# A change to a kernel

A Trainium2 kernel in raw Bass. Each change is traced through the code before it is run; then its result is given, and at the end why.

## The inputs

From the reference program:

~~~python
kernel_name = 'mk_audio_tower_d1_tok_audfeat2048_r4_dc79f2'
~~~

The reference program's inputs, by name, type and shape:

~~~text
x: float32 [32, 256, 512]
L0_tok_Wqkv: float32 [1536, 512]
L0_tok_b_qkv: float32 [1536]
L0_tok_Wout: float32 [512, 512]
L0_tok_b_out: float32 [512]
L0_attn_Wq: float32 [512, 512]
L0_attn_bq: float32 [512]
L0_attn_Wkv: float32 [512, 256]
L0_attn_bkv: float32 [256]
L0_attn_Wo: float32 [512, 512]
L0_attn_bo: float32 [512]
L0_ffn_router_w: float32 [8, 512]
L0_ffn_w1: float32 [8, 512, 256]
L0_ffn_w2: float32 [8, 512, 256]
L0_ffn_w3: float32 [8, 256, 512]
~~~

## The kernel

This version passes the check below. Parts that the changes do not touch are left out, as marked.

~~~python
import numpy as np
import concourse.bass as bass
from concourse import mybir
from contextlib import ExitStack
F32, F32R, BF16, U32 = mybir.dt.float32, mybir.dt.float32r, mybir.dt.bfloat16, mybir.dt.uint32
ACT, ALU, AX = mybir.ActivationFunctionType, mybir.AluOpType, mybir.AxisListType
P = 128
D = 512
KT = D // P
NH, HD = 16, 32
NG = 4
SEG = 64
T = 32 * P
NTILE = T // P
PAIR = 2 * P
NPAIR = NTILE // 2
SCALE = 1.0 / float(np.sqrt(HD))
EPS = 1e-5
NE = 8
# ... lines 20 to 22 left out
XROW = D + 1 + NE
CAP = T + P
SPARE = NBLOCK - 2 * T // P
NSLOT = NE * CAP + SPARE * P
PICKS = 11
DIRECT = 27
W = KT * 3 * D
# ... lines 30 to 43 stand in the diff
        bqk_sb = sb("bqk_sb", [P, 8])
        bv_sb = sb("bv_sb", [P, D])
        bout_sb = sb("bout_sb", [P, D])
        x_raw = sb("x_raw", [P, KT, PAIR])
        x_hi = sb("x_hi", [P, KT, PAIR], F32R)
        x_lo = sb("x_lo", [P, KT, PAIR], F32R)
# ... lines 50 to 59 left out
        h1 = h1_out
        last_probs_T = sb("last_probs_T", [P, 8, P])
        chunk_raw, chunk_hi, chunk_lo = chunk_parts
        consts_in, zeroed, scaled_bias = sem("consts_in"), sem("zeroed"), sem("scaled_bias")
        w_in = [sem(f"w_in{c}") for c in range(5)]
        early_in = sem("early_in")
        wb_in = [sem(f"wb_in{c}") for c in range(3)]
        wb_hi_done, wb_split = sem("wb_hi_done"), sem("wb_split")
        w_hi_done, w_split = sem("w_hi_done"), sem("w_split")
        x_in, x_hi_done, x_split = sem("x_in"), sem("x_hi_done"), sem("x_split")
        qk_full, q_taken, k_taken = sem("qk_full"), sem("q_taken"), sem("k_taken")
# ... lines 71 to 74 left out
        pv_full, y_hi_done, y_lo_done = sem("pv_full"), sem("y_hi_done"), sem("y_lo_done")
        out_full, h1_done = sem("out_full"), sem("h1_done")
        next_h1_in = sem("next_h1_in")
        pool_held = pe_held = held
# ... lines 79 to 86 left out
        def _(sp):
# ... lines 88 to 100 left out
            def store_b(p, a):
# ... lines 102 to 105 left out
                sp.dma_start(h1b_dram[bass.ds((2 * p + a) * P, P), :], h1b[a][:]).then_inc(h1b_stored[a], 16)
# ... lines 107 to 111 left out
            for c in range(3):
                sp.dma_start(wb_parts[c][0], wb[c]).then_inc(wb_in[c], 16)
# ... lines 114 to 128 stand in the diff
                store(p, 0)
# ... lines 130 to 141 stand in the diff
                pool.tensor_copy(x_hi[:], x_raw[:]).then_inc(x_hi_done, 1)
                pool.wait_ge(x_hi_done, p + 1)
                pool.tensor_tensor(x_lo[:], x_raw[:], x_hi[:].bitcast(F32), ALU.subtract).then_inc(x_split, 1)
            def add_bo(p):
                for a in range(2):
                    pool.wait_ge(h1_done, 2 * p + a + 1)
                    if not isinstance(p, int) or p > 0:
                        pool.wait_ge(h1b_stored[a], 16 * p)
                    pool.sem_inc(pool_held, 1)
                    pool.tensor_tensor(h1b[a][:], h1[a][:], bo_sb[:], ALU.add).then_inc(h1b_done, 1)
            def load_chunk(c):
                pool.dma_start(chunk_raw, chunks[bass.ds(c, 1)].rearrange("o p n -> (o p) n")).then_inc(chunk_in, 16)
# ... lines 154 to 172 left out
            for c in range(2):
# ... lines 174 to 177 left out
                pool.tensor_tensor(lo, raw, hi.bitcast(F32), ALU.subtract).then_inc(wb_split, 1)
# ... lines 179 to 184 left out
            for p in range(2, 6):
                prepare(p, 3 * (p - 2), 3)
# ... lines 187 to 192 stand in the diff
        @block.scalar
        def _(act):
            for c in range(5):
                act.wait_ge(w_in[c], 16)
                nc.scalar.copy(his[c], stage[c]).then_inc(w_hi_done, 1)
            act.wait_ge(scaled_bias, 1)
            act.wait_ge(zeroed, 3)
            def take_qk(p):
                for i in range(2):
                    act.wait_ge(qk_full, 4 * p + i + 1)
                    for ft in (2 * i, 2 * i + 1):
# ... lines 204 to 209 stand in the diff
                        for h in range(4):
                            r = slice(HD * h, HD * h + HD)
                            src = bank[2 + i][r, (ft % 2) * PAIR:(ft % 2 + 1) * PAIR]
                            last = nc.scalar.activation(k_blk[r, :, ft, h % 2, :], src.rearrange("p (s k) -> p s k", s=4),
                                                        ACT.Identity, bias=bqk_sb[r, 4 + ft:5 + ft])
                    last.then_inc(k_taken, 1)
# ... lines 216 to 221 left out
            def y_high(p, a):
                act.wait_ge(pv_full, 2 * p + a + 1)
                nc.scalar.copy(y_hi[a][:].rearrange("p k t -> p (k t)"), bank[5][:]).then_inc(y_hi_done, 1)
            def iteration(p, new, old):
                if new:
                    take_qk(p)
                if old:
                    y_high(p - 1, 0)
                if new:
                    exps(p, 0, 0)
                if old:
                    y_high(p - 1, 1)
                if new:
                    exps(p, 0, 1)
# ... lines 236 to 244 stand in the diff
                nc.scalar.copy(last_probs_T[:, 4 * i:4 * i + 4, :].rearrange("p h q -> p (h q)"), bank[i][:]).then_inc(last_taken, 1)
            act.wait_ge(pv_full, 2 * last + 2)
            nc.scalar.copy(y_hi[1][:].rearrange("p k t -> p (k t)"), bank[2][:]).then_inc(y_hi_done, 1)
        @block.vector
        def _(dve):
            nc.vector.memset(v_blk[0][:], 0.0).then_inc(zeroed, 1)
            nc.vector.memset(v_blk[1][:], 0.0).then_inc(zeroed, 1)
# ... lines 252 to 254 left out
            nc.vector.tensor_tensor(x_lo[:], x_raw[:], x_hi[:].bitcast(F32), ALU.subtract).then_inc(x_split, 1)
# ... lines 256 to 278 left out
            def scale_half(p, a, i):
                n = 4 * p + 2 * a + i + 1
                hs = slice(8 * i, 8 * i + 8)
                dve.wait_ge(exp_done, n)
                nc.vector.reciprocal(recip[a][:, hs], sums[a][:, hs]).then_inc(recip_done, 1)
                dve.wait_ge(recip_done, n)
                nc.vector.tensor_tensor(probs[a][:, hs, :], probs[a][:, hs, :],
                                        recip[a][:, hs].unsqueeze(2).to_broadcast([P, 8, SEG]), ALU.mult).then_inc(probs_scaled, 1)
            def scale_probs(p, a):
                for i in range(2):
                    scale_half(p, a, i)
# ... lines 290 to 308 left out
            def iteration(p, new, old, first_old=False):
                if old:
                    scale_probs(p - 1, 0)
                    take_probs_T(p - 1, 0)
                    scale_probs(p - 1, 1)
                if new:
                    take_v(p, 0, old)
                if old:
                    y_low(p - 1, 0)
                    take_probs_T(p - 1, 1)
                if new:
                    maxima(p, 0)
                    maxima(p, 1)
                if new:
                    take_v(p, 1, old)
                if old:
                    y_low(p - 1, 1)
                if old:
                    take_out(p - 1, 0, first_old)
                    take_out(p - 1, 1, first_old)
            iteration(0, True, False)
            iteration(1, True, True, True)
# ... lines 331 to 337 stand in the diff
            y_low(last - 1, 0)
# ... lines 339 to 348 left out
            scale_half(last, 1, 0)
            y_low(last, 0)
            scale_half(last, 1, 1)
            take_out(last, 0, False)
            dve.wait_ge(y_hi_done, 2 * last + 2)
# ... lines 354 to 359 stand in the diff
        def _(pe):
            def project_qk(p, first):
                pe.wait_ge(x_split, p + 1)
                for i in range(4):
# ... lines 364 to 367 left out
                    for half in range(2):
                        e = (2 * i + half) * P
                        dst = bank[i][:, half * PAIR:(half + 1) * PAIR]
                        n = 0
                        for kt in range(KT):
                            for w, x in ((w_hi, x_hi), (w_hi, x_lo), (w_lo, x_hi)):
# ... lines 374 to 379 stand in the diff
                if not first:
                    pe.wait_ge(h1_done, 2 * (p - 1) + a - 1) if not isinstance(p, int) or p > 1 else None
                n = 0
                for kt in range(KT):
                    for x, w in ((x_hi, w_hi), (x_hi, w_lo), (x_lo, w_hi)):
                        last = nc.tensor.matmul(bank[6 + a][:], x[:, kt, a * P:(a + 1) * P], w[:, kt, 2 * D:3 * D],
                                                start=n == 0, stop=n == 3 * KT - 1)
                        n += 1
                last.then_inc(v_full, 1)
# ... lines 389 to 394 stand in the diff
                        last = nc.tensor.transpose(bank[4 + i][:, (hp % 4) * P:(hp % 4 + 1) * P],
                                                   probs[a][:, 2 * hp:2 * hp + 2, :].rearrange("p h k -> p (h k)"), ident[:])
                    last.then_inc(pT_full, 1)
            def scores(p, a):
                pe.wait_ge(q_taken, 2 * (p + 1))
                pe.wait_ge(k_taken, 2 * (p + 1))
                pe.sem_inc(pe_held, 1)
# ... lines 402 to 431 left out
            def iteration(p, new, old, first_old=False):
                if new:
                    project_qk(p, not old)
                if old:
                    transpose_probs(p - 1, 0, first_old)
                if new:
                    project_v(p, 0, not old)
                if old:
                    weigh_values(p - 1, 0, bank[5], probs_T, pT_taken, 4 * (p - 1) + 2)
                if new:
                    project_v(p, 1, not old)
                if old:
                    transpose_probs(p - 1, 1, first_old)
                if new:
                    scores(p, 0)
                    scores(p, 1)
                if old:
                    weigh_values(p - 1, 1, bank[5], probs_T, pT_taken, 4 * (p - 1) + 4)
                    project_out(p - 1, 0, new)
                    project_out(p - 1, 1, new)
# ... lines 452 to 459 stand in the diff
                    t = nc.tensor.transpose(bank[i][:, (hp % 4) * P:(hp % 4 + 1) * P],
                                            probs[1][:, 2 * hp:2 * hp + 2, :].rearrange("p h k -> p (h k)"), ident[:])
                t.then_inc(pT_full, 1)
            last = NPAIR - 1
# ... lines 464 to 473 stand in the diff
         "top": [sb(f"top{k}", [P, 4]) for k in range(2)], "hit": sb("hit", [P, 4, NE]), "hit_m8": sb("hit_m8", [P, 4, NE]),
# ... lines 475 to 479 left out
    for n in ("prepared", "logits_taken", "picked", "gap_done", "chosen_done", "exp_gap_done", "ranked", "slot_steps", "ranks_taken", "w0_done", "weight_steps",
              "weighed", "xn2_stored", "pads_in"):
        r[n] = ctx.enter_context(nc.semaphore("r_" + n))
    r["held"] = held
    for n in ("xrow_in", "scattered"):
        r[n] = [ctx.enter_context(nc.semaphore(f"r_{n}{i}")) for i in range(4)]
# ... lines 486 to 568 left out
    pe.sem_inc(r["held"], 1)
    nc.tensor.matmul(ranks[:, 0:(n + 1) * NE], r["before_16"][:], r["chosen"][:, js.start:5].rearrange("p j e -> p (j e)"), start=True, stop=False)
    for j in range(n):
        last = nc.tensor.matmul(ranks[:, (j + 1) * NE:(n + 1) * NE], r["ones"][:], r["chosen"][:, js.start + j].unsqueeze(1).to_broadcast([P, n - j, NE]),
                                start=False, stop=j == n - 1)
# ... lines 574 to 580 left out
    nc.vector.tensor_tensor(r["base"][:], r["base"][:], ranks[:, n * NE:(n + 1) * NE], ALU.add).then_inc(r["ranks_taken"], 1)
# ... lines 582 to 599 left out
        pool.sem_inc(r["held"], 1)
    pool.tensor_copy(slots_of(r, c)[:, js], r["slot_f"][:, js])
    pool.wait_ge(r["w0_done"], c + 1)
    pool.sem_inc(r["held"], 1)
# ... lines 604 to 609 left out
def scatter_rows(pool, r, xs_dram, c, j, landed):
    row = rows_of(c).start + j - places(c).start
    pool.wait_ge(r["weighed"], c + 1)
    pool.sem_inc(r["held"], 1)
    if landed is not None:
        pool.wait_ge(r["xrow_in"][j], landed)
        pool.sem_inc(r["held"], 1)
    for k in range(2):
        pool.indirect_dma_start(xs_dram, bass.IndirectOffsetOnAxis(slots_of(r, c)[:, j, k:k + 1], 0), r["xrows"][:, row], None).then_inc(r["scattered"][j], 16)
def load_rows(sp, r, xn_dram, t, j, sent):
    sp.wait_ge(r["xn2_stored"], 16 * (t + 1))
    sp.sem_inc(r["held"], 1)
    if sent is not None:
        sp.wait_ge(r["scattered"][j], sent)
        sp.sem_inc(r["held"], 1)
    sp.dma_start(r["xrows"][:, j, 0:D], xn_dram[bass.ds(t * P, P), :]).then_inc(r["xrow_in"][j], 16)
# ... lines 626 to 632 stand in the diff
        sem = lambda name: ctx.enter_context(nc.semaphore("b_" + name))
        bank = [ctx.enter_context(nc.psum_tensor(f"b_bank{i}", [P, 512], F32)) for i in range(8)]
        (_, wq_hi, wq_lo), (_, wkv_hi, wkv_lo), (wo_stage, _, _) = wb_parts
        wo_hi, wo_lo = sb("wo_hi", [P, KT, D], F32R), sb("wo_lo", [P, KT, D], F32R)
# ... lines 637 to 647 stand in the diff
        neg_max, sums, recip = sb("neg_max", [P, NH]), sb("sums", [P, NH]), sb("recip", [P, NH])
        probs = sb("probs", [P, NG, 4, P])
        probs_T = sb("probs_T", [P, NG, 4 * P])
        recip_d, recip_T = sb("recip_d", [P, 4, NG, HD]), sb("recip_T", [P, 4 * P])
        y, y_hi, y_lo = sb("y", [P, 4 * P]), sb("y_hi", [P, 4, P], F32R), sb("y_lo", [P, 4, P], F32R)
        resid, h2 = h1b
        stats2, mv2, var2, rstd2 = sb("stats2", [P, 6]), sb("mv2", [P, 2]), sb("var2", [P, 1]), sb("rstd2", [P, 1])
# ... lines 655 to 668 stand in the diff
        s_full, max_done, exp_done = sem("s_full"), sem("max_done"), sem("exp_done")
        recip_done, spread, rT_full, rT_taken = (sem(n) for n in ("recip_done", "spread", "rT_full", "rT_taken"))
        pT_full, pT_taken, pv_full = sem("pT_full"), sem("pT_taken"), sem("pv_full")
        y_done, y_hi_done, y_lo_done, wo_full = sem("y_done"), sem("y_hi_done"), sem("y_lo_done"), sem("wo_full")
# ... lines 673 to 677 left out
        known = lambda t: isinstance(t, int)
        block = ctx.enter_context(nc.Block(no_gpsimd_drain=True))
        @block.sync
        def _(sp):
            def load_h1(t):
                sp.wait_ge(xn1_done, t)
                sp.dma_start(h1, h1_dram[bass.ds(t * P, P), :]).then_inc(h1_in, 16)
            def load_residual(t):
                if not known(t) or t > 0:
                    sp.wait_ge(h2_done, t)
                sp.dma_start(resid[:], h1b_dram[bass.ds(t * P, P), :]).then_inc(resid_in, 16)
            def store_h2(t):
                sp.wait_ge(h2_done, t + 1)
                sp.dma_start(h2_dram[bass.ds(t * P, P), :], h2[:]).then_inc(h2_stored, 16)
            def store_xn2(t):
                sp.wait_ge(xn2_done, t + 1)
                sp.dma_start(xn_dram[bass.ds(t * P, P), :], xn2[:]).then_inc(xn2_stored, 16)
# ... lines 695 to 701 stand in the diff
            sp.dma_start(*w3_load).then_inc(consts_in, 16)
            load_h1(2)
            load_h1(3)
            def iteration(t, more_h1):
                store_h2(t - 2)
                load_residual(t - 1)
                if more_h1:
                    load_h1(t + 2)
                if not known(t) or t - 2 < DIRECT:
                    store_xn2(t - 2)
# ... lines 712 to 735 left out
            sp.wait_ge(kv_full, NTILE)
            for e, half in ((2, 1), (3, 0), (3, 1)):
                load_half(sp, halves, halves_dram, halves_in, e, half)
            sp.wait_ge(h2_stored, 16 * NTILE)
            sp.wait_ge(xn2_stored, 16 * DIRECT)
            sp.wait_ge(tables_in, 16 * len(tables))
            sp.wait_ge(consts_in, 16 * (2 + SPARE))
# ... lines 743 to 750 stand in the diff
            def rotate(t):
                pool.wait_ge(k_taken, t + 1)
                half = HD // 2
                for a, b in ((0, half), (half, 0)):
                    last = pool.tensor_tensor(rope_s[:, :, a:a + half], qk[:, :, b:b + half],
                                              sin_sb[:, a:a + half].unsqueeze(1).to_broadcast([P, NH + NG, half]), ALU.mult)
                last.then_inc(sin_done, 1)
            def spread_recip(t):
                pool.wait_ge(recip_done, t + 1)
                pool.sem_inc(pool_held, 1)
                pool.tensor_copy(recip_d[:].rearrange("p j g d -> p g j d"),
                                 recip[:].rearrange("p (g j) -> p g j", j=4).unsqueeze(3).to_broadcast([P, NG, 4, HD])).then_inc(spread, 1)
            def move_v(t):
# ... lines 764 to 766 left out
                pool.sem_inc(pool_held, 1)
                pool.tensor_copy(v[:], v_next[:]).then_inc(v_moved, 1)
            def iteration(i, new, mid, late, next_norm):
                if next_norm:
                    rstd(i + 1, var1, rstd1, var1_done, rstd1_done)
                if new:
                    rotate(i)
                if mid:
                    spread_recip(i - 1)
                if late:
# ... lines 777 to 783 stand in the diff
            pool.memset(r["ones"][:], 1.0).then_inc(r["prepared"], 1)
            pool.memset(r["chosen"][:, 4], 0.0).then_inc(r["prepared"], 1)
            pool.tensor_copy(r["before_16"][:], small["before"][:]).then_inc(r["prepared"], 1)
            pool.tensor_copy(r["base"][:], small["slot_base"][:]).then_inc(r["prepared"], 1)
# ... lines 788 to 822 left out
        def _(act):
# ... lines 824 to 826 left out
            def xT_high(t):
                act.wait_ge(xT_full, t + 1)
                nc.scalar.copy(xT_hi[:].rearrange("p k t -> p (k t)"), bank[4][:]).then_inc(xT_hi_done, 1)
# ... lines 830 to 863 left out
            def iteration(i, new, mid, routed, next_norm):
                if routed:
                    take_xn2_T(i - 3)
                if mid:
                    exps(i - 1, (3,))
                if new:
                    take_v(i)
                if mid:
                    take_probs_T(i - 1)
                    take_recip_T(i - 1)
                if new:
                    take_qT_kT(i)
                if next_norm:
                    xT_high(i + 1)
                if routed:
                    take_logits(i - 3)
                if mid:
# ... lines 881 to 887 stand in the diff
            with act.Fori(3, 8) as i:
                iteration(i, True, True, True, True)
            exp_of_gap(nc, act, r, 0)
            with act.Fori(8, 12) as i:
                iteration(i, True, True, True, True)
            with act.Fori(3, 7) as u:
# ... lines 894 to 903 left out
            exp_of_gap(nc, act, r, 7)
# ... lines 905 to 911 stand in the diff
                dve.sem_inc(dve_held, 1)
                nc.vector.bn_aggr(mv[:], stats[:]).then_inc(mv_done, 1)
                dve.wait_ge(mv_done, t + 1)
                dve.sem_inc(dve_held, 1)
                nc.vector.tensor_scalar_add(var[:], mv[:, 1:2], EPS).then_inc(var_done, 1)
            def norm(t, out, src, mv, rstd, rstd_done, done):
                dve.wait_ge(rstd_done, t + 1)
                nc.vector.tensor_scalar(out[:], src, mv[:, 0:1], rstd[:], ALU.subtract, ALU.mult).then_inc(done, 1)
            def stats_of_h1(t):
                if not known(t) or t > 0:
                    dve.wait_ge(h1_in, 16 * t)
                norm_stats(t, h1, stats1, mv1, var1, stats1_done, mv1_done, var1_done)
            def norm_h1(t):
                norm(t, xn1, h1, mv1, rstd1, rstd1_done, xn1_done)
            def xT_low(t):
                dve.wait_ge(xT_hi_done, t + 1)
                nc.vector.tensor_tensor(xT_lo[:].rearrange("p k t -> p (k t)"), bank[4][:],
                                        xT_hi[:].rearrange("p k t -> p (k t)").bitcast(F32), ALU.subtract).then_inc(xT_lo_done, 1)
# ... lines 930 to 932 left out
            def take_k(t):
                dve.wait_ge(kv_full, t + 1)
                nc.vector.tensor_tensor(qk[:, NH:, :].rearrange("p h d -> p (h d)"), bank[5][:, 0:P], bk_sb[:], ALU.add).then_inc(k_taken, 1)
                dve.wait_ge(k_taken, t + 1)
                nc.vector.tensor_tensor(rope_c[:], qk[:], cos_sb[:].unsqueeze(1).to_broadcast([P, NH + NG, HD]), ALU.mult).then_inc(cos_done, 1)
# ... lines 938 to 966 left out
            def norm_h2(t):
                if not known(t) or 0 < t < DIRECT:
                    dve.wait_ge(xn2_stored, 16 * t)
                out = r["xrows"][:, t - DIRECT + 4, 0:D] if known(t) and t >= DIRECT else xn2
                norm(t, out, h2[:], mv2, rstd2, rstd2_done, xn2_done)
            def take_parts(t):
                dve.wait_ge(parts_full, t + 1)
                nc.vector.tensor_copy(parts[:], bank[5][:, PAIR:PAIR + P]).then_inc(parts_taken, 1)
            m8 = small["expert_m8"]
# ... lines 976 to 986 stand in the diff
                if second is not None:
                    largest(nc, dve, r, logits, second, 1)
# ... lines 989 to 1015 left out
                if next_norm:
                    xT_low(i + 1)
                if new:
                    maxima(i)
                if mid:
# ... lines 1021 to 1032 stand in the diff
            for i in range(4, 6):
                iteration(i, True, True, True, True, True)
# ... lines 1035 to 1055 left out
        def _(pe):
# ... lines 1057 to 1064 left out
            def transpose_x(t):
                pe.wait_ge(xn1_done, t + 1)
                if not known(t) or t > 1:
                    pe.wait_ge(rT_taken, t - 1)
                elif t == 1:
                    pe.wait_ge(q_taken, 1)
                for kt in range(KT):
                    last = nc.tensor.transpose(bank[4][:, kt * P:(kt + 1) * P], xn1[:, kt * P:(kt + 1) * P], ident[:])
                last.then_inc(xT_full, 1)
# ... lines 1074 to 1166 left out
            def add_parts(t, new):
# ... lines 1168 to 1170 left out
                else:
                    pe.wait_ge(h2_done, min(t + 2, NTILE))
# ... lines 1173 to 1179 stand in the diff
                if late:
                    project_out(i - 2)
                if routed:
                    route(i - 3, new)
                if mid:
                    transpose_probs(i - 1)
                    transpose_recip(i - 1, new)
                if new:
                    transpose_qk(i)
                if mid:
                    weigh_values(i - 1)
                if next_norm:
                    transpose_x(i + 1)
                if new:
                    mask(i)
                if routed:
# ... lines 1196 to 1202 stand in the diff
            iteration(3, True, True, True, True, True)
            def count(i, c):
                pe.wait_ge(logits_taken, i - 3)
                rank(nc, pe, r, bank[6][:, PAIR:], c)
            with pe.Fori(4, 8) as i:
# ... lines 1208 to 1226 left out
def routed_experts(nc, logits, r, halves_dram, halves, halves_in, w3, small, xn_dram, xs_dram, pads, out_dram):
    ctx = ExitStack()
    with ctx:
        sb = lambda name, shape, dt=F32: ctx.enter_context(nc.sbuf_tensor("d_" + name, shape, dt, side="right"))
        sem = lambda name: ctx.enter_context(nc.semaphore("d_" + name))
        bank = [ctx.enter_context(nc.psum_tensor(f"d_bank{i}", [P, 512], F32)) for i in range(8)]
        ident, expert_m8, up_to, slot_base, tok, col, block_at, others_all = (small[n] for n in ("ident", "expert_m8", "up_to", "slot_base", "tok", "col", "block_at", "others_all"))
# ... lines 1234 to 1253 left out
        pool_held = sp_held = r["held"]
# ... lines 1255 to 1263 left out
        def write_pads(engine, experts):
            engine.wait_ge(pads_known, 1)
            for e in experts:
                at = engine.value_load(pads_at[0:1, e:e + 1], min_val=0, max_val=NE * CAP - P)
                engine.dma_start(xs_dram[bass.ds(at, P), :], pads[2 * P:3 * P, :]).then_inc(r["pads_in"], 16)
        @block.sync
        def _(sp):
            write_pads(sp, range(3))
            sp.wait_ge(rows_known, 1)
            at = [sp.value_load(rows_at[0:1, b:b + 1], min_val=0, max_val=NSLOT - P) for b in range(4)]
# ... lines 1274 to 1286 left out
        def _(act):
            exp_of_gap(nc, act, r, 8)
            write_pads(act, range(3, NE))
            def load_block(b, slot):
                at = act.value_load(rows_at[0:1, bass.ds(b, 1)], min_val=0, max_val=NSLOT - P)
# ... lines 1292 to 1305 left out
            def iteration(b, k, up, down, nxt, more):
                if down:
                    take_hidden(b - 1)
                if up:
                    gate_of(b, k % 2)
                if nxt:
                    take_x(b + 1)
                if more:
                    load_block(b + 3, (k + 3) % 4)
# ... lines 1315 to 1324 left out
        def _(pool):
# ... lines 1326 to 1360 left out
        def _(dve):
# ... lines 1362 to 1374 left out
            V.tensor_copy(pads_at[:], r["base"][0:1, :]).then_inc(pads_known, 1)
            step(V.tensor_tensor(count[:], r["base"][:], slot_base[:], ALU.subtract))
# ... lines 1377 to 1408 left out
            def iteration(b, k, up, down, nxt):
                if up:
                    hidden_of(b, k % 2)
                if nxt:
                    x_low(b + 1)
                if down:
                    weigh(b - 1, (k + 1) % 2, (k + 3) % 4)
# ... lines 1416 to 1426 left out
        def _(pe):
            rank(nc, pe, r, bank[1], 8)
            pe.wait_ge(experts_known, 1)
            def transpose_x(b, slot):
                pe.wait_ge(xg_in[slot], 4 * (b - slot) + 16)
                if not isinstance(b, int) or b > 0:
                    pe.wait_ge(xg_T_taken, b)
                for kt in range(KT):
                    last = nc.tensor.transpose(bank[0][:, kt * P:(kt + 1) * P], xg[slot][:, kt * P:(kt + 1) * P], ident[:])
                last.then_inc(xg_T_full, 1)
            def expert_of(b):
                return pe.value_load(expert[0:1, bass.ds(b, 1)], min_val=0, max_val=NE - 1)
            def up(b, par, e):
# ... lines 1440 to 1444 left out
                for kt in range(KT):
                    w_hi, w_lo = (halves_flat[:, bass.ds(e * (2 * EXP12) + half * EXP12 + kt * D, D)].bitcast(F32R) for half in range(2))
# ... lines 1447 to 1462 left out
            def iteration(b, k, is_up, is_down, nxt, e_before=None):
                e = expert_of(b) if is_up else None
                if is_down:
                    transpose_hidden(b - 1, (k + 1) % 2)
                if is_up:
                    up(b, k % 2, e)
                if nxt:
                    transpose_x(b + 1, (k + 1) % 4)
                if is_down:
                    down(b - 1, (k + 1) % 2, e_before)
                return e
# ... lines 1474 to 1510 left out
SMALL = {"ident": [P, P], "mask": [P, 4, P], "part_sum": [P, NE], "cos": [P, HD], "sin": [P, HD], "bq": [P, D], "bk": [P, P], "bv_col": [P, 1], "bo": [P, D], "router": [P, KT, HD]}
TABLES = {"before": [P, P], "expert_m8": [P, NE], "expert_id": [P, NE], "up_to": [P, NE, NE], "slot_base": [P, NE], "tok": [P, NTILE],
          "col": [P, NBLOCK], "block_at": [P, NBLOCK], "others_all": [P, NBLOCK]}
def build(nc, a, out):
    h1_dram = nc.dram_tensor("h1_dram", (T, D), F32).ap()
    h1b_dram = nc.dram_tensor("h1b_dram", (T, D), F32).ap()
    xn_dram = nc.dram_tensor("xn_dram", (T, D), F32).ap()
    xs_dram = nc.dram_tensor("xs_dram", (NSLOT, XROW), F32).ap()
    with ExitStack() as ctx:
        base = (nc.sbuf_base + 31) // 32 * 32
        arena = ctx.enter_context(nc.sbuf_tensor("weights_arena", [P, 4 * W], F32))
        small = {n: ctx.enter_context(nc.sbuf_tensor("small_" + n, shape, F32, side="right")) for n, shape in {"ident": [P, P], **TABLES}.items()}
# ... lines 1523 to 1525 left out
        wb_parts = [
# ... lines 1527 to 1530 left out
        wa_parts = (in_arena(raw, 3 * D), over_arena("wqkv_hi", 0, 3 * D)[:], over_arena("wqkv_lo", W, 3 * D)[:])
        spare = raw + KT * (2 * D + PAIR)
        assert spare + 2 * D <= 3 * W
        chunk_parts = (arena[:, spare:spare + D], nc.alloc_sbuf_tensor_at("chunk_hi", [P, D], F32R, offset=base + 4 * (spare + D))[:])
        halves_dram = nc.dram_tensor("halves_dram", (2, NTILE, P, D), F32).ap()
        w3 = arena[:, 0:NE * EXP3]
        halves = nc.alloc_sbuf_tensor_at("halves", [P, NE, 2, EXP12], F32, offset=base + 4 * NE * EXP3)[:]
        assert NE * EXP3 + 3 * D <= 2 * W and NE * (EXP3 + 2 * EXP12) * 4 <= nc.sbuf_usable_end - base
        loads = lambda names: [(small[n][:], a[n]) for n in names]
        attention_ctx = ExitStack()
        small.update({n: attention_ctx.enter_context(nc.sbuf_tensor("small_" + n, shape, F32)) for n, shape in SMALL.items() if n != "ident"})
        h1_out = [attention_ctx.enter_context(nc.sbuf_tensor(f"h1_out{i}", [P, D], F32)) for i in range(2)]
        next_h1 = attention_ctx.enter_context(nc.sbuf_tensor("next_h1", [P, D], F32))[:]
        held = ctx.enter_context(nc.semaphore("held"))
# ... lines 1545 to 1557 stand in the diff
def laid_out(x, L0_tok_Wqkv, L0_tok_b_qkv, L0_tok_Wout, L0_tok_b_out, L0_attn_Wq, L0_attn_bq, L0_attn_Wkv, L0_attn_bkv,
             L0_attn_Wo, L0_attn_bo, L0_ffn_router_w, L0_ffn_w1, L0_ffn_w2, L0_ffn_w3):
    c = np.ascontiguousarray
    by_rows = lambda w: c(np.asarray(w).reshape(KT, P, -1).transpose(1, 0, 2))
    repeated = lambda b: c(np.broadcast_to(np.asarray(b), (P, b.shape[0])))
# ... lines 1563 to 1567 left out
    w12 = np.concatenate([np.asarray(L0_ffn_w1), np.asarray(L0_ffn_w2)], axis=2)
# ... lines 1569 to 1596 left out
~~~

## The check

Each version is built for the chip and then run in the instruction-level simulator with its race detector on. The run must end, and the outputs must be finite and agree with the reference within bounds. A version can fail by a data race, a semaphore race, a deadlock, NaN or inf, wrong values, a read of memory that it has not written, or a refusal by the build. The simulator fills memory that was never written with NaN and refuses most reads of bytes that still belong to an earlier tile.

## Change 1, to the kernel above

~~~diff
--- before.py
+++ after.py
@@ -30,14 +30,16 @@
 EXP12 = KT * D
 EXP3 = 2 * D
 def dilated_attention(nc, x_pairs, wqkv, bqk, bv, wout, bout, bo_sb, h1_dram, h1b_dram, h1_stored, h1b_stored, h1_out, h1b, next_h1, wa_parts, ident, early_loads, wb, wb_parts,
-                      chunks, chunk_parts, halves_dram, held):
+                      chunks, chunk_parts, halves_dram, held, tile0, bq_sb):
     ctx = ExitStack()
     with ctx:
         sb = lambda name, shape, dt=F32: ctx.enter_context(nc.sbuf_tensor("a_" + name, shape, dt))
         sem = lambda name: ctx.enter_context(nc.semaphore("a_" + name))
         bank = [ctx.enter_context(nc.psum_tensor(f"a_bank{i}", [P, 512], F32)) for i in range(8)]
         w_stage, w_hi, w_lo = wa_parts
-        wo_stage = sb("wo_stage", [P, KT, D])
+        wo_stage = tile0["wo_stage"]
+        (_, wq_hi, wq_lo), (_, wkv_hi, wkv_lo), _ = wb_parts
+        xT_hi, xT_lo, qk = tile0["xT_hi"], tile0["xT_lo"], tile0["qk"]
         wo_hi = sb("wo_hi", [P, KT, D], F32R)
         wo_lo = sb("wo_lo", [P, KT, D], F32R)
         bqk_raw = sb("bqk_raw", [P, 8])
@@ -114,15 +116,17 @@
             load(2)
             store(0, 0)
             store(0, 1)
+            sp.wait_ge(h1_stored[0], 16)
+            sp.dma_start(next_h1, h1_dram[0:P, :]).then_inc(next_h1_in, 16)
             with sp.Fori(2, NPAIR - 1) as p:
                 load(p + 1)
                 store_b(p - 2, 0)
                 store_b(p - 2, 1)
                 store(p - 1, 0)
                 store(p - 1, 1)
-            for a in range(2):
-                sp.wait_ge(h1_stored[a], 16 * (NPAIR - 2))
-            sp.dma_start(next_h1, h1_dram[0:P, :]).then_inc(next_h1_in, 16)
+            sp.wait_ge(h1_stored[1], 16)
+            sp.wait_ge(tile0["xn1_done"], 1)
+            sp.dma_start(next_h1, h1_dram[P:2 * P, :]).then_inc(tile0["h1_in"], 16)
             for p in (NPAIR - 2, NPAIR - 1):
                 store_b(p - 1, 0)
                 store_b(p - 1, 1)
@@ -130,12 +134,12 @@
                 store(p, 1)
             store_b(NPAIR - 1, 0)
             store_b(NPAIR - 1, 1)
-            sp.wait_ge(next_h1_in, 16)
             sp.wait_ge(early_in, 16 * len(early_loads))
             sp.wait_ge(wb_in[2], 16)
         @block.gpsimd
         def _(pool):
             pool.memset(k_blk[:], 0.0).then_inc(zeroed, 1)
+            pool.memset(tile0["minus_half"][:], -0.5).then_inc(tile0["zeroed"], 1)
             def split(p):
                 pool.wait_ge(x_in, 16 * (p + 1))
                 pool.sem_inc(pool_held, 1)
@@ -187,6 +191,10 @@
             with pool.Fori(6, NPAIR - 1) as p:
                 prepare(p, 2 * p, 2)
             prepare(NPAIR - 1, 2 * (NPAIR - 1), 1)
+            pool.wait_ge(tile0["zeroed"], 1)
+            pool.wait_ge(tile0["var1_done"], 1)
+            pool.sem_inc(pool_held, 1)
+            pool.tensor_tensor(tile0["rstd1"][:], tile0["var1"][:], tile0["minus_half"][:], ALU.pow).then_inc(tile0["rstd1_done"], 1)
             add_bo(NPAIR - 2)
             split_chunk(NTILE - 1, False)
             pool.wait_ge(chunk_stored, 2 * 16 * NTILE)
@@ -204,6 +212,9 @@
                         last = nc.scalar.activation(q_T[:, ft, :], bank[i][:, (ft % 2) * PAIR:(ft % 2 + 1) * PAIR],
                                                     ACT.Identity, bias=bqk_sb[:, ft:ft + 1], scale=SCALE)
                     last.then_inc(q_taken, 1)
+                if isinstance(p, int) and p == NPAIR - 1:
+                    act.wait_ge(tile0["xT_full"], 1)
+                    nc.scalar.copy(xT_hi[:].rearrange("p k t -> p (k t)"), bank[4][:]).then_inc(tile0["xT_hi_done"], 1)
                 for i in range(2):
                     act.wait_ge(qk_full, 4 * p + i + 3)
                     for ft in (2 * i, 2 * i + 1):
@@ -236,9 +247,10 @@
                     exps(p, 1, 0)
                     exps(p, 1, 1)
             iteration(0, True, False)
-            with act.Fori(1, NPAIR) as p:
+            with act.Fori(1, NPAIR - 1) as p:
                 iteration(p, True, True)
             last = NPAIR - 1
+            iteration(last, True, True)
             y_high(last, 0)
             for i in range(2):
                 act.wait_ge(pT_full, 4 * last + 3 + i)
@@ -331,7 +343,19 @@
             with dve.Fori(2, NPAIR - 1) as p:
                 iteration(p, True, True)
             last = NPAIR - 1
-            scale_probs(last - 1, 0)
+            dve.wait_ge(next_h1_in, 16)
+            nc.vector.bn_stats(tile0["stats1"][:], next_h1).then_inc(tile0["stats1_done"], 1)
+            dve.wait_ge(tile0["stats1_done"], 1)
+            nc.vector.bn_aggr(tile0["mv1"][:], tile0["stats1"][:]).then_inc(tile0["mv1_done"], 1)
+            dve.wait_ge(tile0["mv1_done"], 1)
+            nc.vector.tensor_scalar_add(tile0["var1"][:], tile0["mv1"][:, 1:2], EPS).then_inc(tile0["var1_done"], 1)
+            scale_half(last - 1, 0, 0)
+            dve.wait_ge(tile0["rstd1_done"], 1)
+            nc.vector.tensor_scalar(tile0["xn1"][:], next_h1, tile0["mv1"][:, 0:1], tile0["rstd1"][:], ALU.subtract, ALU.mult).then_inc(tile0["xn1_done"], 1)
+            scale_half(last - 1, 0, 1)
+            dve.wait_ge(tile0["xT_hi_done"], 1)
+            nc.vector.tensor_tensor(xT_lo[:].rearrange("p k t -> p (k t)"), bank[4][:],
+                                    xT_hi[:].rearrange("p k t -> p (k t)").bitcast(F32), ALU.subtract).then_inc(tile0["xT_lo_done"], 1)
             take_probs_T(last - 1, 0)
             scale_probs(last - 1, 1)
             take_v(last, 0, True)
@@ -354,6 +378,9 @@
             nc.vector.tensor_tensor(y_lo[1][:].rearrange("p k t -> p (k t)"), bank[2][:],
                                     y_hi[1][:].rearrange("p k t -> p (k t)").bitcast(F32), ALU.subtract).then_inc(y_lo_done, 1)
             add_bo(last, 0)
+            dve.wait_ge(tile0["q_full"], 1)
+            dve.wait_ge(early_in, 16 * len(early_loads))
+            nc.vector.tensor_tensor(qk[:, 0:NH, :].rearrange("p h d -> p (h d)"), bank[4][:], bq_sb[:], ALU.add).then_inc(tile0["q_taken"], 1)
             take_out(last, 1, False)
             add_bo(last, 1)
         @block.tensor
@@ -374,6 +401,12 @@
                                 last = nc.tensor.matmul(dst, w[:, kt, e:e + P], x[:, kt, :], start=n == 0, stop=n == 3 * KT - 1)
                                 n += 1
                     last.then_inc(qk_full, 1)
+                    if i == 1 and isinstance(p, int) and p == NPAIR - 1:
+                        pe.wait_ge(tile0["xn1_done"], 1)
+                        pe.wait_ge(y_lo_done, 2 * p - 2)
+                        for kt in range(KT):
+                            t = nc.tensor.transpose(bank[4][:, kt * P:(kt + 1) * P], tile0["xn1"][:, kt * P:(kt + 1) * P], ident[:])
+                        t.then_inc(tile0["xT_full"], 1)
             def project_v(p, a, first):
                 if first:
                     pe.wait_ge(w_split, 4)
@@ -389,6 +422,8 @@
             def transpose_probs(p, a, peeled):
                 if not peeled or a:
                     pe.wait_ge(y_lo_done, 2 * p + a)
+                if isinstance(p, int) and p == NPAIR - 2 and a == 0:
+                    pe.wait_ge(tile0["xT_lo_done"], 1)
                 for i in range(2):
                     pe.wait_ge(probs_scaled, 4 * p + 2 * a + i + 1)
                     for hp in range(4 * i, 4 * i + 4):
@@ -452,8 +487,14 @@
             iteration(0, True, False)
             pe.wait_ge(early_in, 16 * len(early_loads))
             iteration(1, True, True, True)
-            with pe.Fori(2, NPAIR) as p:
+            with pe.Fori(2, NPAIR - 1) as p:
                 iteration(p, True, True)
+            iteration(NPAIR - 1, True, True)
+            def project_first(dst, w_hi, w_lo, products):
+                for n in products:
+                    x, w = ((xT_hi, w_hi), (xT_hi, w_lo), (xT_lo, w_hi))[n % 3]
+                    m = nc.tensor.matmul(dst, x[:, n // 3], w[:, n // 3], start=n == 0, stop=n == 3 * KT - 1)
+                return m
             def transpose_last(i):
                 pe.wait_ge(probs_scaled, 4 * last + 3 + i)
                 for hp in range(4 * i, 4 * i + 4):
@@ -464,10 +505,15 @@
             transpose_probs(last, 0, False)
             weigh_values(last, 0, bank[5], probs_T, pT_taken, 4 * last + 2)
             transpose_last(0)
+            pe.wait_ge(wb_split, 2)
+            project_first(bank[4][:], wq_hi, wq_lo, range(0, 4))
             project_out(last, 0, False)
             transpose_last(1)
+            project_first(bank[4][:], wq_hi, wq_lo, range(4, 7))
             weigh_values(last, 1, bank[2], last_probs_T, last_taken, 2)
+            project_first(bank[4][:], wq_hi, wq_lo, range(7, 12)).then_inc(tile0["q_full"], 1)
             project_out(last, 1, False)
+            project_first(bank[5][:, 0:PAIR], wkv_hi, wkv_lo, range(12)).then_inc(tile0["kv_full"], 1)
 def routing_state(nc, ctx, held):
     sb = lambda name, shape, dt=F32: ctx.enter_context(nc.sbuf_tensor("r_" + name, shape, dt, side="right"))
     r = {"before_16": sb("before_16", [P, P], BF16), "ones": sb("ones", [P, P], BF16), "base": sb("base", [P, NE]),
@@ -626,7 +672,18 @@
 def load_half(engine, halves, halves_dram, halves_in, e, half):
     engine.dma_start(halves[:, e, half].rearrange("p (k n) -> p k n", k=KT),
                      halves_dram[half, e * KT:(e + 1) * KT].rearrange("k p n -> p k n")).then_inc(halves_in[e], 16)
-def causal_attention(nc, h1_dram, h1b_dram, h1, h1_stored, h1b_stored, h1b, wb_parts, small, h2_dram, xn_dram, logits, tables, w3_load, r, xs_dram, pads, halves, halves_dram, halves_in):
+def first_tile_state(nc, ctx):
+    base = (nc.sbuf_base + 31) // 32 * 32
+    wo_stage = ctx.enter_context(nc.sbuf_tensor("wo_stage", [P, KT, D], F32))
+    at = lambda name, shape, dt, words: nc.alloc_sbuf_tensor_at(name, shape, dt, offset=base + 4 * words)
+    sb = lambda name, shape: ctx.enter_context(nc.sbuf_tensor("b_" + name, shape, F32))
+    f = {"wo_stage": wo_stage, "xT_hi": at("b_xT_hi", [P, KT, P], F32R, 0), "xT_lo": at("b_xT_lo", [P, KT, P], F32R, D), "qk": at("b_qk", [P, NH + NG, HD], F32, 2 * D),
+         "stats1": sb("stats1", [P, 6]), "mv1": sb("mv1", [P, 2]), "var1": sb("var1", [P, 1]), "rstd1": sb("rstd1", [P, 1]), "minus_half": sb("minus_half", [P, 1]),
+         "xn1": sb("xn1", [P, D])}
+    for n in ("zeroed", "h1_in", "stats1_done", "mv1_done", "var1_done", "rstd1_done", "xn1_done", "xT_full", "xT_hi_done", "xT_lo_done", "q_full", "kv_full", "q_taken"):
+        f[n] = ctx.enter_context(nc.semaphore("b_" + n))
+    return f
+def causal_attention(nc, tile0, h1_dram, h1b_dram, h1, h1_stored, h1b_stored, h1b, wb_parts, small, h2_dram, xn_dram, logits, tables, w3_load, r, xs_dram, pads, halves, halves_dram, halves_in):
     ctx = ExitStack()
     with ctx:
         sb = lambda name, shape, dt=F32: ctx.enter_context(nc.sbuf_tensor("b_" + name, shape, dt))
@@ -637,11 +694,7 @@
         ident, mask_f, cos_sb, sin_sb, bq_sb, bk_sb, bv_sb, router_sb, part_sum = (small[n] for n in ("ident", "mask", "cos", "sin", "bq", "bk", "bv_col", "router", "part_sum"))
         ident_16 = sb("ident_16", [P, P], BF16)
         mask_16 = sb("mask_16", [P, 4, P], BF16)
-        minus_half = sb("minus_half", [P, 1])
-        stats1, mv1, var1, rstd1 = sb("stats1", [P, 6]), sb("mv1", [P, 2]), sb("var1", [P, 1]), sb("rstd1", [P, 1])
-        xn1 = sb("xn1", [P, D])
-        xT_hi, xT_lo = sb("xT_hi", [P, KT, P], F32R), sb("xT_lo", [P, KT, P], F32R)
-        qk = sb("qk", [P, NH + NG, HD])
+        minus_half, stats1, mv1, var1, rstd1, xn1, xT_hi, xT_lo, qk = (tile0[n] for n in ("minus_half", "stats1", "mv1", "var1", "rstd1", "xn1", "xT_hi", "xT_lo", "qk"))
         v_next, v = sb("v_next", [P, NG * HD]), sb("v", [P, NG * HD])
         rope_c, rope_s, rot = (sb(n, [P, NH + NG, HD]) for n in ("rope_c", "rope_s", "rot"))
         qT, kT = sb("qT", [P, 4, P]), sb("kT", [P, P])
@@ -655,14 +708,14 @@
         xn2 = sb("xn2", [P, D])
         xn2_T = sb("xn2_T", [P, KT, P])
         parts = sb("parts", [P, P])
-        zeroed, consts_16 = sem("zeroed"), sem("consts_16")
+        consts_16 = sem("consts_16")
         tables_in, consts_in = sem("tables_in"), r["pads_in"]
         w_hi_done, w_split = sem("w_hi_done"), sem("w_split")
-        h1_in, resid_in = sem("h1_in"), sem("resid_in")
-        stats1_done, mv1_done, var1_done, rstd1_done, xn1_done = (sem(n) for n in ("stats1_done", "mv1_done", "var1_done", "rstd1_done", "xn1_done"))
+        h1_in, resid_in = tile0["h1_in"], sem("resid_in")
+        stats1_done, mv1_done, var1_done, rstd1_done, xn1_done = (tile0[n] for n in ("stats1_done", "mv1_done", "var1_done", "rstd1_done", "xn1_done"))
         stats2_done, mv2_done, var2_done, rstd2_done, xn2_done = (sem(n) for n in ("stats2_done", "mv2_done", "var2_done", "rstd2_done", "xn2_done"))
-        xT_full, xT_hi_done, xT_lo_done = sem("xT_full"), sem("xT_hi_done"), sem("xT_lo_done")
-        q_full, kv_full, q_taken, k_taken = sem("q_full"), sem("kv_full"), sem("q_taken"), sem("k_taken")
+        xT_full, xT_hi_done, xT_lo_done = tile0["xT_full"], tile0["xT_hi_done"], tile0["xT_lo_done"]
+        q_full, kv_full, q_taken, k_taken = tile0["q_full"], tile0["kv_full"], tile0["q_taken"], sem("k_taken")
         v_taken, v_moved = sem("v_taken"), sem("v_moved")
         cos_done, sin_done, rope_done = sem("cos_done"), sem("sin_done"), sem("rope_done")
         qT_full, kT_full, qT_taken, kT_taken = sem("qT_full"), sem("kT_full"), sem("qT_taken"), sem("kT_taken")
@@ -695,7 +748,6 @@
             for a in range(2):
                 sp.wait_ge(h1_stored[a], 16 * NPAIR)
                 sp.wait_ge(h1b_stored[a], 16 * NPAIR)
-            load_h1(1)
             load_residual(0)
             for dst, src in tables:
                 sp.dma_start(dst, src).then_inc(tables_in, 16)
@@ -743,8 +795,6 @@
             sp.wait_ge(resid_in, 16 * NTILE)
         @block.gpsimd
         def _(pool):
-            pool.memset(minus_half[:], -0.5).then_inc(zeroed, 1)
-            pool.wait_ge(zeroed, 1)
             def rstd(t, var, out, var_done, done):
                 pool.wait_ge(var_done, t + 1)
                 pool.tensor_tensor(out[:], var[:], minus_half[:], ALU.pow).then_inc(done, 1)
@@ -777,7 +827,6 @@
                     rstd(i - 2, var2, rstd2, var2_done, rstd2_done)
                 if new:
                     move_v(i)
-            rstd(0, var1, rstd1, var1_done, rstd1_done)
             iteration(0, True, False, False, True)
             iteration(1, True, True, False, True)
             pool.wait_ge(tables_in, 16 * len(tables))
@@ -881,7 +930,6 @@
                     y_high(i - 1)
                 if new:
                     exps(i, (0, 1, 2))
-            xT_high(0)
             iteration(0, True, False, False, True)
             iteration(1, True, True, False, True)
             iteration(2, True, True, False, True)
@@ -905,7 +953,6 @@
             iteration(NTILE + 2, False, False, True, False)
         @block.vector
         def _(dve):
-            dve.wait_ge(zeroed, 1)
             def norm_stats(t, src, stats, mv, var, stats_done, mv_done, var_done):
                 nc.vector.bn_stats(stats[:], src).then_inc(stats_done, 1)
                 dve.wait_ge(stats_done, t + 1)
@@ -976,11 +1023,13 @@
             def iteration(i, new, mid, late, routed, next_norm, ranked=None, weighed=None, first=None, second=None):
                 if ranked is not None:
                     take_ranks(nc, dve, r, bank[0 if known(i) and i > NTILE else 6][:, PAIR:], ranked)
-                if new:
+                if known(i) and i == 0:
+                    take_k(i)
+                elif new:
                     take_q(i)
                 if next_norm:
                     stats_of_h1(i + 1)
-                if new:
+                if new and not (known(i) and i == 0):
                     take_k(i)
                 if first is not None:
                     largest(nc, dve, r, logits, first, 0)
@@ -1021,12 +1070,9 @@
                     y_low(i - 1)
                 if late:
                     norm_h2(i - 2)
-            stats_of_h1(0)
-            norm_h1(0)
-            xT_low(0)
+            iteration(0, True, False, False, False, True)
             dve.wait_ge(w_hi_done, 1)
             nc.vector.tensor_tensor(wo_lo[:], wo_stage, wo_hi[:].bitcast(F32), ALU.subtract).then_inc(w_split, 1)
-            iteration(0, True, False, False, False, True)
             iteration(1, True, True, False, False, True)
             iteration(2, True, True, True, False, True)
             iteration(3, True, True, True, True, True)
@@ -1173,7 +1219,7 @@
                     pe.wait_ge(logits_taken, t)
                 nc.tensor.matmul(bank[6][:, P:P + NE], parts[:], part_sum[:], start=True, stop=True).then_inc(logits_full, 1)
             def iteration(i, new, mid, late, routed, next_norm):
-                if new:
+                if new and not (known(i) and i == 0):
                     project(i)
                 if routed:
                     transpose_xn2(i - 3)
@@ -1196,7 +1242,6 @@
                     add_parts(i - 3, new)
                 if new:
                     scores(i)
-            transpose_x(0)
             iteration(0, True, False, False, False, True)
             iteration(1, True, True, False, False, True)
             iteration(2, True, True, True, False, True)
@@ -1545,13 +1590,14 @@
         h1b_out = [attention_ctx.enter_context(nc.sbuf_tensor(f"h1b_out{i}", [P, D], F32)) for i in range(2)]
         h1_stored = [ctx.enter_context(nc.semaphore(f"h1_stored{i}")) for i in range(2)]
         h1b_stored = [ctx.enter_context(nc.semaphore(f"h1b_stored{i}")) for i in range(2)]
+        tile0 = first_tile_state(nc, attention_ctx)
         with nc.sbuf_tensor("chunk_lo", [P, D], F32R) as chunk_lo:
             dilated_attention(nc, a["x_pairs"], a["wqkv"], a["bqk"], a["bv"], a["wout"], a["bout"], small["bo"], h1_dram, h1b_dram, h1_stored, h1b_stored, h1_out, h1b_out, next_h1,
-                              wa_parts, small["ident"], loads(SMALL), (a["wq"], a["wkv"], a["wo"]), wb_parts, a["w12"], chunk_parts + (chunk_lo[:],), halves_dram, held)
+                              wa_parts, small["ident"], loads(SMALL), (a["wq"], a["wkv"], a["wo"]), wb_parts, a["w12"], chunk_parts + (chunk_lo[:],), halves_dram, held, tile0, small["bq"])
         logits = ctx.enter_context(nc.sbuf_tensor("logits", [P, NTILE * NE], F32, side="right"))
         r = routing_state(nc, ctx, held)
         halves_in = [ctx.enter_context(nc.semaphore(f"halves_in{e}")) for e in range(NE)]
-        causal_attention(nc, h1_dram, h1b_dram, next_h1, h1_stored, h1b_stored, h1b_out, wb_parts, small, out, xn_dram, logits, loads(TABLES),
+        causal_attention(nc, tile0, h1_dram, h1b_dram, next_h1, h1_stored, h1b_stored, h1b_out, wb_parts, small, out, xn_dram, logits, loads(TABLES),
                          (w3.rearrange("p (e n) -> p e n", e=NE), a["w3"].rearrange("e p n -> p e n")), r, xs_dram, a["pads"], halves, halves_dram, halves_in)
         attention_ctx.close()
         routed_experts(nc, logits, r, halves_dram, halves, halves_in, w3, small, xn_dram, xs_dram, a["pads"], out)
~~~

### Trace

1. The hunks, in order.
- Signature: `tile0` and `bq_sb` are added. `wo_stage` becomes `tile0["wo_stage"]`; `xT_hi`, `xT_lo`, `qk` are taken from `tile0`.
- SP (first block): the `next_h1` load of tile 0 moves to just after `store(0, 1)`. After the loop a second load (rows P:2P) increments `h1_in`. The end wait on `next_h1_in` is removed.
- Pool: memset of `minus_half`; `pow` into `rstd1` after `prepare(15, 30, 1)`.
- Act: copy bank 4 to `xT_hi` inside `take_qk(15)`; the loop now ends at 15 and iteration 15 is static.
- DVE: stats, norm and `xT_lo` of tile 0 around `scale_half(14, 0, *)`; later the q add into `qk`.
- PE: transposes of `xn1` into bank 4 in `project_qk(15)`; an `xT_lo_done` wait in `transpose_probs(14, 0)`; static iteration 15; `project_first` into banks 4 and 5.
- `first_tile_state`: buffers and 13 semaphores; three tensors overlaid on `wo_stage`.
- Second block: tile 0's stats, norm, transpose, q projection and q add are removed; `load_h1(1)` is removed; `wo_lo` is computed after `iteration(0)`.

2. Overlay sizes. `wo_stage` has 4*512 = 2048 words. `xT_hi` takes words 0 to 511, `xT_lo` 512 to 1023, `qk` 1024 to 1663 (20*32 = 640). All fit without overlap. `base` is rounded to 32 immediately before `wo_stage` is allocated, the same form as the arena. `chunk_lo` opens later and closes earlier, so stack order holds. The first block grows by `xn1` (2048 bytes) plus five small tensors; the second by 8192 - 6656 = 1536 bytes. The totals include left-out allocations and cannot be formed.

3. Could `xT_hi` overwrite `wo_stage` while the Wout split still reads it? Act copied the hi parts itself. The lo reader is left out, but the split results must reach PE before `project_out(0, ...)`. Act's write follows `wait_ge(tile0["xT_full"], 1)`, from PE in pair 15. DVE's `xT_lo` follows Act's increment, and `qk` follows `q_full`. Ordered through PE.

4. SP loads. NPAIR is 16. `sp.wait_ge(h1_stored[0], 16)` follows `store(0, 0)`. Can later stores' partial increments meet the 16? The Trainium skill page on DMA warns that two in-flight DMAs sharing a semaphore can mix counts. At the first wait only one store on that semaphore has been issued. For `h1_stored[1]`, `store(1, 1)` reads the same `h1[1]` that `take_out` rewrites, so reuse must follow store 0's completion; that line is left out, but the buffer reuse already needs it. Rows P:2P are thus landed.

5. `next_h1` reuse. The second load waits `xn1_done >= 1`. DVE reads `next_h1` in `bn_stats` and in the `tensor_scalar` that increments `xn1_done`; the former is closed by `stats1_done`. The first DMA was waited by DVE through `next_h1_in`, so write after write is ordered too. In the second block `stats_of_h1(1)` waits `h1_in` 16, and `load_h1(2)` waits `xn1_done` 2. The removed end wait lost no cover.

6. Does the new chain deadlock? DVE leaves its loop after p=14. `stats1`, `mv1`, `var1` need only tile 0. `scale_half(14, 0, 0)` needs `exp_done` 57, from Act iteration 14 after `scores(14, 0)`. `rstd1_done` needs Pool past `prepare(15, 30, 1)`. The split there needs `x_in` 256, from `load(15)` in SP trip 14. The trailing `add_bo(NPAIR - 2)` suggests that `prepare(15)` holds `add_bo(13)`: `h1_done` 28 comes from DVE `take_out(13, 1)` in trip 14, and `h1b_stored` 16*13 from `store_b(12)` in SP trip 14. All precede SP's new `xn1_done` wait. The body of `prepare` is left out; chunk loads are on Pool, and the printed Act iteration has no chunk work. `add_bo(14)` comes after the `pow`, so nothing circles there.

7. PE in `project_qk(15)`: after i=1 it has given `qk_full` 61 and 62, so Act takes both q halves before it waits `xT_full`. PE waits `xn1_done` 1 (step 6) and `y_lo_done` 28, which DVE reached in `y_low(13, 1)`. Then Act gives `xT_hi_done`, while PE continues into banks 2 and 3. DVE computes `xT_lo`, and PE `transpose_probs(14, 0)` waits `xT_lo_done`. Every wait points back to earlier work; there is no cycle.

8. Is bank 4 free at the transposes? Its last use is `transpose_probs(13, 1)`; `weigh_values(13, 1, ..., 4 * 13 + 4)` on PE waited for DVE's copies. `project_v`'s wait on `h1_done` for pair p-2 indicates that the out product shares banks 6 and 7. Act and DVE read bank 4 in turn through `xT_hi_done`. The Trainium skill's PSUM page makes two engines on one bank and quadrant an error; here PE returns only after `xT_lo_done`. No conflict.

9. Tail on PE. `weigh_values(15, 0, ..., 62)` proves bank 4 taken before `project_first` starts there. The group is products 0 to 3, 4 to 6, 7 to 11, start at 0 and stop at 11. Between the pieces PE writes banks 6, 1 and 2, so could another start clear its bits? The PSUM page limits clearing to the bank written; bank 4 stays intact. `xT_lo` was waited in step 7. `wb_split` 2 covers the wq and wkv parts. The page's rule of 512 fp32 per bank holds for 512 and 256 columns.

10. Bank 5 for kv: pair 15's first half is read by Act `y_high(15, 0)` and DVE `y_low(15, 0)`. `project_out(15, 0)` consumes `y_hi[0]` and `y_lo[0]`, so its wait (left out) must cover both readers; kv is issued after it. The second half uses bank 2.

11. DVE q add: `q_full` comes after `weigh_values(15, 1, ...)`. Its inputs are `probs_scaled` 64, given by `scale_half(15, 1, 1)`, Act's two `last_taken` copies, and v from DVE's `take_v(15, 1)`. DVE's `y_hi_done` 32 wait is met by Act after `pv_full` 32. None needs `take_out(15, 1)`. `bq_sb` is covered by the `early_in` wait. One PSUM and one SBUF input is legal.

12. Pool additions: `tensor_tensor` pow on [P,1] in SBUF, with waits on its own memset and on `var1_done`. No PSUM operand. The second block drops the `zeroed` waits; `minus_half` is complete from here and the semaphore has moved with it.

13. Second block, tile 0. `take_k(0)` waits `kv_full` 1 and reads `bank[5][:, 0:P]`, now under a `b_bank5` handle. Who wrote these bytes? Both blocks allocate eight whole banks in the same order, the second after its predecessor's context closed, so index 5 names the same physical bank; the data persists. `rope_c` reads `qk[:, 0:NH]`, written before `q_taken`. `transpose_x(1)` waits `q_taken` 1, already met, protecting bank 4. `project(1)` raises `q_full` and `kv_full` to 2, matching `take_q(1)` and `take_k(1)`.

14. Could delaying `wo_lo` block `iteration(0)`? DVE there needs `kv_full`, `h1_in`, `rstd1_done` 2, `sin_done`, `xT_hi_done` 2 and the scores of tile 0. `project_out(0)` first runs in PE iteration 2, after DVE's `w_split`. Any wait on `w_split` at the head of PE's block is left out; none stands between the three printed iteration calls. Act's `xT_high(1)` overwrites `xT_hi` after `xT_full` 2, behind PE's last read.

15. Static iteration 15 on Act and PE: the printed `isinstance` tests behave as intended, and `transpose_probs` receives p = 14 as an integer. Trips 1 to 14 and 2 to 14 remain in the loops, so no pair is skipped or repeated.

16. No fault is found in the printed lines. The riskiest access is the borrowed bank 4 in the middle of the pipeline, closed by `pe.wait_ge(tile0["xT_lo_done"], 1)`; next is kv carried in bank 5 across the block boundary, closed by `dve.wait_ge(kv_full, t + 1)` on the same physical bank. Residual risk lies in the space total and left-out waits. The forecast is that the version will pass.

Verdict before the run: it passes the check (chance of passing: 81 in 100).

### Result

The version read memory that it had not written, or went out of bounds.

~~~text
RuntimeError: Attempt to read data for psum tensor b_bank5 (id: 14) accessed memory that's potentially conflicting with
  - a_bank5 (line 38, 
~~~

## Why change 1 failed

Another version passed the same check. Against the failing version:

~~~diff
--- before.py
+++ after.py
@@ -35,7 +35,7 @@
     with ctx:
         sb = lambda name, shape, dt=F32: ctx.enter_context(nc.sbuf_tensor("a_" + name, shape, dt))
         sem = lambda name: ctx.enter_context(nc.semaphore("a_" + name))
-        bank = [ctx.enter_context(nc.psum_tensor(f"a_bank{i}", [P, 512], F32)) for i in range(8)]
+        bank = tile0["bank"]
         w_stage, w_hi, w_lo = wa_parts
         wo_stage = tile0["wo_stage"]
         (_, wq_hi, wq_lo), (_, wkv_hi, wkv_lo), _ = wb_parts
@@ -680,6 +680,7 @@
     f = {"wo_stage": wo_stage, "xT_hi": at("b_xT_hi", [P, KT, P], F32R, 0), "xT_lo": at("b_xT_lo", [P, KT, P], F32R, D), "qk": at("b_qk", [P, NH + NG, HD], F32, 2 * D),
          "stats1": sb("stats1", [P, 6]), "mv1": sb("mv1", [P, 2]), "var1": sb("var1", [P, 1]), "rstd1": sb("rstd1", [P, 1]), "minus_half": sb("minus_half", [P, 1]),
          "xn1": sb("xn1", [P, D])}
+    f["bank"] = [ctx.enter_context(nc.psum_tensor(f"ab_bank{i}", [P, 512], F32)) for i in range(8)]
     for n in ("zeroed", "h1_in", "stats1_done", "mv1_done", "var1_done", "rstd1_done", "xn1_done", "xT_full", "xT_hi_done", "xT_lo_done", "q_full", "kv_full", "q_taken"):
         f[n] = ctx.enter_context(nc.semaphore("b_" + n))
     return f
@@ -688,7 +689,7 @@
     with ctx:
         sb = lambda name, shape, dt=F32: ctx.enter_context(nc.sbuf_tensor("b_" + name, shape, dt))
         sem = lambda name: ctx.enter_context(nc.semaphore("b_" + name))
-        bank = [ctx.enter_context(nc.psum_tensor(f"b_bank{i}", [P, 512], F32)) for i in range(8)]
+        bank = tile0["bank"]
         (_, wq_hi, wq_lo), (_, wkv_hi, wkv_lo), (wo_stage, _, _) = wb_parts
         wo_hi, wo_lo = sb("wo_hi", [P, KT, D], F32R), sb("wo_lo", [P, KT, D], F32R)
         ident, mask_f, cos_sb, sin_sb, bq_sb, bk_sb, bv_sb, router_sb, part_sum = (small[n] for n in ("ident", "mask", "cos", "sin", "bq", "bk", "bv_col", "router", "part_sum"))
~~~

The first block ends with `project_first(bank[5][:, 0:PAIR], wkv_hi, wkv_lo, range(12))`, which writes the k and v projections of tile 0 through the handle `a_bank5`. That context then closes. The second block allocates its own `b_bank{i}` tensors. The change removed `project(i)` for `i == 0`, so nothing writes `b_bank5` before `take_k(0)` waits `kv_full` and reads `bank[5][:, 0:P]` under the new handle. The bytes there still belong to `a_bank5`, and the simulator refuses the read; the part of the message that is shown names these two tensors, though not the instruction that read. The deciding rule is the check's: most reads of bytes that still belong to an earlier tile are refused, and this one was.

The repair allocates `ab_bank{i}` once in `f["bank"]`, in the longer-lived `attention_ctx`, and both blocks take `bank = tile0["bank"]`. Writer and reader then share one handle and one live allocation. This gives the data a guaranteed lifetime as well as satisfying the checker.

On a chip the failing version would likely read the right values, since both lists take eight 2 KiB banks, the message shows index 5 overlapping, and the Trainium skill's PSUM page says nothing resets PSUM data within a process. Not run.

The trace in hindsight. Step 13 went wrong. It found the very access, `take_k(0)` reading `bank[5][:, 0:P]` "now under a `b_bank5` handle", then closed it with "the same physical bank; the data persists". That argues for the chip, while the check refuses most reads of bytes that still belong to an earlier tile. The two `psum_tensor` lists, one per `ExitStack`, and the removal of `project(0)` showed a read through a handle with no write under that name. Step 16 repeated the mistake by closing the kv carry with `dve.wait_ge(kv_full, t + 1)`, an ordering wait that says nothing about ownership.

Step 2 holds: `wo_stage` was already in the first block, and the second trades 6656 bytes for its 8192, which is 1536 more. Step 9 says PE writes banks 6, 1 and 2 between the pieces; bank 6 for `project_out` stands on no printed line, but the conclusion about clearing holds for any bank other than 4.

To carry over. When a change lets one block write PSUM or SBUF that a later block reads, check that both use the same tensor handle, allocated in a context that outlives both; the same physical address and a semaphore wait do not satisfy this simulator.
